# Two attention layers around a residual convolution on a style-normalised image

A Trainium2 kernel in raw Bass, and a series of changes to it. Each change is traced through the code, then its result is given.

`sp` streams the weights of two layers from HBM in slots of 2048 columns, 152 per layer, through `extra` (four slots) and the two eight-slot halves of `ring`. Each reload follows a wait on `slots_used`, which `pe` raises after the last matmul of a slot, and `pe` waits on `extra_landed` and `half_landed` before it reads a slot. The matmuls accumulate in eight PSUM banks; `act` copies banks out and evaluates table functions, `dve` does the softmax, statistics and image additions, and `pool` writes constants and applies gains. The last half loaded into `ring` comes in the pieces of `LAST_PIECES`, each with a semaphore of `last_landed`, and its result plus the residual gives the last four rows of each window. Those rows leave through `windows_last` and the others through `out`; counted semaphores order all engines.

## The inputs

The reference program's inputs, by name, type and shape:

~~~text
x: float32 [1, 16, 64, 64]
L0_conv_style: float32 [1, 16, 64, 64]
L1_conv_pn_g: float32 [1024]
L1_conv_pn_b: float32 [1024]
L1_conv_Wqk_p: float32 [1024, 2048]
L1_conv_Wv_p: float32 [1024, 1024]
L1_conv_conv_p_w: float32 [128, 1, 3, 3]
L1_conv_conv_p_b: float32 [128]
L1_conv_Wout_p: float32 [1024, 1024]
L1_conv_pln_g: float32 [1024]
L1_conv_pln_b: float32 [1024]
L1_conv_Wqk_w: float32 [1024, 2048]
L1_conv_wn_g: float32 [16384]
L1_conv_wn_b: float32 [16384]
L1_conv_Wv_w: float32 [16384, 1024]
L1_conv_conv_w_w: float32 [128, 1, 3, 3]
L1_conv_conv_w_b: float32 [128]
L1_conv_Wout_w: float32 [1024, 16384]
L2_conv_w1: float32 [16, 16, 3, 3]
L2_conv_b1: float32 [16]
L2_conv_w2: float32 [16, 16, 3, 3]
L2_conv_b2: float32 [16]
L3_conv_pn_g: float32 [1024]
L3_conv_pn_b: float32 [1024]
L3_conv_Wqk_p: float32 [1024, 2048]
L3_conv_Wv_p: float32 [1024, 1024]
L3_conv_conv_p_w: float32 [128, 1, 3, 3]
L3_conv_conv_p_b: float32 [128]
L3_conv_Wout_p: float32 [1024, 1024]
L3_conv_pln_g: float32 [1024]
L3_conv_pln_b: float32 [1024]
L3_conv_Wqk_w: float32 [1024, 2048]
L3_conv_wn_g: float32 [16384]
L3_conv_wn_b: float32 [16384]
L3_conv_Wv_w: float32 [16384, 1024]
L3_conv_conv_w_w: float32 [128, 1, 3, 3]
L3_conv_conv_w_b: float32 [128]
L3_conv_Wout_w: float32 [1024, 16384]
~~~

## The kernel

This version passes the check below. Parts that the changes do not touch are left out, as marked.

~~~python
from contextlib import ExitStack
import numpy as np
import concourse.bass as bass
from concourse import mybir
F32 = mybir.dt.float32
ALU = mybir.AluOpType
ACT = mybir.ActivationFunctionType
AX = mybir.AxisListType
P = 128
C, IMG = 16, 64
HEADS = 8
XM = P // C
NX8 = IMG // XM
WIN = 32
NWIN = (IMG // WIN) ** 2
TOK = (IMG // XM) ** 2
PD = XM * XM * C
KT = PD // P
WD = WIN * WIN * C
SLOT = 2048
QUARTER = 4
HALF = 8
TURN = 2 * HALF
BANK = 512
EPS = 1e-5
SCALE = float(P) ** -0.5
OFF = -1e30
N_QKP, N_VP, N_QKW, N_OUTP = PD * 2 * PD // (P * SLOT), PD * PD // (P * SLOT), PD * 2 * PD // (P * SLOT), PD * PD // (P * SLOT)
N_VW, N_OUTW = WD * PD // (P * SLOT), PD * WD // (P * SLOT)
S_QKP = 0
S_VP = S_QKP + N_QKP
S_QKW = S_VP + N_VP
S_OUTP = S_QKW + N_QKW
S_VW = S_OUTP + N_OUTP
S_OUTW = S_VW + N_VW
PER_LAYER = S_OUTW + N_OUTW
TURNS = N_VW // TURN
GROUP = PD // P
N_HALVES = (TURN + N_VW + N_OUTW) // HALF
assert TURNS * TURN == N_VW == N_OUTW and HALF == GROUP and S_VW == TURN + 2 * QUARTER
WIDE = 384
SPLIT = 4
LAST_PIECES = ((0, BANK, 0, SPLIT), (0, WIDE, SPLIT, 6), (0, WIDE, 6, 8), (WIDE, BANK, SPLIT, 7), (WIDE, BANK, 7, 8))
def piece_at(n):
    at = sum(4 * (c1 - c0) * (h1 - h0) for c0, c1, h0, h1 in LAST_PIECES[:n])
    c0, c1, h0, h1 = LAST_PIECES[n]
    return at, at + 4 * (c1 - c0) * (h1 - h0)
assert piece_at(len(LAST_PIECES) - 1)[1] == HALF * SLOT
CONST = {}
_at = 0
for _name, _n in (("blur", IMG), ("pool", 32), ("mask_p", TOK), ("band", 3 * XM), ("edge", 2),
                  ("mask_w", 32), ("spread", P), ("repeat", P)):
    CONST[_name] = (_at, _n)
    _at += _n
N_CONST = _at
C_LOW = CONST["mask_w"][0]
LOW = 32
V_WNG, V_WNB, V_PNG, V_PNB, V_PLG, V_PLB, V_CPB, V_CWB, V_CPW, V_CWW = 0, 128, 256, 264, 272, 280, 288, 289, 290, 299
N_VEC = 308
N_L2 = 2 * 9 * C + 2
N_TABLE = 2 * N_VEC + C_LOW
N_LOW = N_CONST - C_LOW + N_L2
def constants():
    c = np.zeros((P, N_CONST), np.float32)
    def put(name, a):
        c[:a.shape[0], CONST[name][0]:CONST[name][0] + a.shape[1]] = a
# ... lines 67 to 78 left out
    put("mask_p", np.where(np.equal.outer(np.tile(win, 2), win), 0.0, OFF))
    q = np.arange(32)
    put("mask_w", np.where(np.equal.outer(q // 4, q // 4), 0.0, OFF))
    put("spread", np.tile(np.equal.outer(q, place // 2 * 4 + win), (1, 2)))
# ... lines 83 to 86 left out
def build(nc, images, table_in, low_in, ends, halves, last, out, windows_last):
    with ExitStack() as ctx:
        def sb(name, *shape):
            return ctx.enter_context(nc.sbuf_tensor(name, list(shape), F32))
        def sem(name):
            return ctx.enter_context(nc.semaphore(name))
# ... lines 93 to 129 left out
        bank = [ctx.enter_context(nc.psum_tensor(f"bank{i}", [P, BANK], F32)) for i in range(8)]
        def cc(name, rows=P):
            a, n = CONST[name]
            if a >= C_LOW:
                return low[0:rows, a - C_LOW:a - C_LOW + n]
            return table[0:rows, 2 * N_VEC + a:2 * N_VEC + a + n]
# ... lines 136 to 141 left out
        def a3(i, n):
            return area[i][:, :].rearrange("p (a b) -> p a b", b=n)
# ... lines 144 to 181 left out
        l0_part = front[:, C * IMG:2 * C * IMG].rearrange("p (s n) -> p s n", s=2)
        l0_blur = front[:, 2 * C * IMG:2 * C * IMG + 4 * BANK].rearrange("p (s n) -> p s n", s=2)
        out_rows = extra[0:IMG, 0:2 * BANK]
        def slot_of(s):
            if s < QUARTER or S_VW - QUARTER <= s < S_VW:
                return extra[:, s % QUARTER * SLOT:(s % QUARTER + 1) * SLOT]
            at = (s - (QUARTER if s < S_VW else S_VW)) % TURN * SLOT
            return ring[:, at:at + SLOT]
        def used(L, s):
            return L * PER_LAYER + s
        def added(L, g=0):
            return L * (2 + 2 * TURNS) + 2 + g
        LAST = WIN - 4
        block = ctx.enter_context(nc.Block())
        @block.sync
        def _(sp):
            sp.dma_start(l0_in[:, :, :], images).then_inc(images_landed, 16)
            sp.dma_start(table[:, :], table_in).then_inc(table_landed, 16)
            def load_end(L, n):
                sp.dma_start(extra[:, :], ends[2 * L + n]).then_inc(extra_landed, 16)
            def load_half(L, t, b, lo=0, hi=HALF):
                sp.dma_start(ring[:, (b * HALF + lo) * SLOT:(b * HALF + hi) * SLOT],
                             halves[t * 2 + (L * N_HALVES + 2 + b)][:, lo * SLOT:hi * SLOT]).then_inc(half_landed[b], 16)
            for L in range(2):
                load_end(L, 0)
                if L == 0:
                    sp.dma_start(low[:, :], low_in).then_inc(low_landed, 16)
                if L:
                    sp.wait_ge(slots_used, used(L, -HALF))
                load_half(L, -1, 0)
                if L:
                    sp.wait_ge(slots_used, used(L, 0))
                else:
                    sp.wait_ge(image_turned, 1)
                load_half(L, -1, 1)
                sp.wait_ge(slots_used, used(L, QUARTER))
                load_end(L, 1)
                sp.wait_ge(slots_used, used(L, 2 * QUARTER))
                load_half(L, 0, 0, 0, QUARTER)
                sp.wait_ge(slots_used, used(L, 3 * QUARTER))
                load_half(L, 0, 0, QUARTER, HALF)
                sp.wait_ge(slots_used, used(L, 5 * QUARTER))
                load_half(L, 0, 1)
                with sp.Fori(1, 2 * TURNS - L) as t:
                    for b in range(2):
                        sp.wait_ge(slots_used, t * TURN + (used(L, S_VW) + b * HALF - HALF))
                        load_half(L, t, b)
            t = 2 * TURNS - 1
            sp.wait_ge(slots_used, used(1, S_VW) + t * TURN - HALF)
            load_half(1, t, 0)
            for n, landed in enumerate(last_landed):
                lo, hi = piece_at(n)
                sp.wait_ge(slots_used, used(1, S_VW) + t * TURN - HALF + (hi + SLOT - 1) // SLOT)
                sp.dma_start(ring[:, HALF * SLOT + lo:HALF * SLOT + hi], last[:, lo:hi]).then_inc(landed, 16)
            sp.wait_ge(rows_copied, 2)
            for wy in range(2):
                sp.dma_start(out[wy], out_rows[wy * WIN:wy * WIN + LAST, :]).then_inc(rows_stored, 16)
            sp.wait_ge(wide_copied, 1)
            sp.dma_start(windows_last[:, 0:WIDE], area[5][:, 0:WIDE]).then_inc(rows_stored, 16)
            sp.wait_ge(last_copied, 1)
            sp.dma_start(windows_last[:, WIDE:BANK], area[5][:, WIDE:BANK]).then_inc(last_stored, 16)
        @block.tensor
        def _(pe):
            mm = nc.tensor.matmul
            def turn(dst, src, rows=P):
                return mm(dst, src, ident[0:rows, 0:rows], start=True, stop=True, is_transpose=True)
            def half_there(L, t, b):
                fills = (N_HALVES // 2 + 1, N_HALVES // 2)[b]
                before = 1 if t is None else (3, 2)[b]
                pe.wait_ge(half_landed[b], (0 if t is None else t) * 16 + 16 * (L * fills + before))
            def first_there(L, s):
                if s in (0, S_VW - QUARTER):
                    pe.wait_ge(extra_landed, 16 * (2 * L + (2 if s else 1)))
                elif s in (QUARTER, QUARTER + HALF):
                    half_there(L, None, s // HALF)
            pe.wait_ge(blur_y_built, 1)
            pe.wait_ge(images_landed, 16)
            for pair in range(8):
                m = mm(bank[pair // 4][:, pair % 4 * P:pair % 4 * P + P], l0_in[:, 2 * pair:2 * pair + 2, :].rearrange("p c x -> p (c x)"),
                       blur_y, start=True, stop=True)
# ... lines 262 to 283 left out
            for x8 in range(NX8):
                for xh in range(2):
                    m = mm(bank[4][xh * 64:xh * 64 + 64, x8 * 64:x8 * 64 + 64], l0_blur[:, 1, x8 * 64:x8 * 64 + 64], ident[:, xh * 64:xh * 64 + 64],
                           start=True, stop=True)
            m.then_inc(image_turned, 1)
            pe.wait_ge(pads_zeroed, 1)
            pe.wait_ge(low_landed, 16)
            mm(bank[7][:, 0:N_L2], cc("repeat", C), l2[:, :], start=True, stop=True).then_inc(l2_repeated, 1)
            with pe.Fori(0, 2) as L:
                pe.wait_ge(image_ready, L + 1)
                mm(bank[0][:, :], ones, pixels, start=True, stop=True).then_inc(sums, 1)
                pe.wait_ge(py_ready, L + 1)
                pe.wait_ge(table_landed, 16)
# ... lines 297 to 300 left out
                pe.wait_ge(sq_ready, L + 1)
                mm(bank[0][:, :], ones, area[1][:, :], start=True, stop=True).then_inc(var_sums, 1)
                pe.wait_ge(pooled_copied, L + 1)
                mm(bank[2][:, 0:32], ones, pooled[:, :, :, :].rearrange("p a b c -> p (a b c)"), start=True, stop=True).then_inc(pool_sums, 1)
                pe.wait_ge(sqw_ready, L + 1)
                mm(bank[1][:, :], ones, area[3][:, :], start=True, stop=True).then_inc(var_sums, 1)
                pe.wait_ge(sqp_ready, L + 1)
                mm(bank[3][:, 128:160], ones, pooled_q[:, :, :].rearrange("p a b -> p (a b)"), start=True, stop=True).then_inc(var_sums, 1)
                fl = a3(0, TOK)
                pe.wait_ge(fl_ready, L + 1)
                for s in range(S_QKP, S_VP):
                    first_there(L, s)
                    w = slot_of(s).rearrange("p (m h b d) -> p m b h d", m=2, b=2, d=P)
                    for m2 in range(2):
                        for b in range(2):
                            m = mm(bank[4 + m2][b * 64:b * 64 + 64, :], fl[:, s - S_QKP, :], w[:, m2, b], start=(s == S_QKP), stop=(s == S_VP - 1))
                    m.then_inc(slots_used, 1)
                for s in range(S_VP, S_QKW):
                    first_there(L, s)
                    w = slot_of(s).rearrange("p (t h b d) -> p t b h d", t=2, b=2, d=P)
                    for t in range(2):
                        kt = 2 * (s - S_VP) + t
                        for b in range(2):
                            m = mm(bank[6][b * 64:b * 64 + 64, :], fl[:, kt, :], w[:, t, b], start=(kt == 0), stop=(kt == KT - 1))
                    m.then_inc(slots_used, 1)
                def qk_of_windows(lo, hi):
                    for s in range(lo, hi):
                        first_there(L, s)
                        w = slot_of(s)
                        for j in range(4):
                            m = mm(bank[7][32 * j:32 * j + 32, :], pooled_n[:, s - S_QKW, :], w[:, j * BANK:(j + 1) * BANK],
                                   start=(s == S_QKW), stop=(s == S_OUTP - 1))
                        m.then_inc(slots_used, 1)
                    return m
# ... lines 335 to 363 left out
                pe.wait_ge(wqkt_copied, L + 1)
                mm(bank[3][0:32, 256:288], wqk_t[:, 0, :], wqk_t[:, 1, :], start=True, stop=True).then_inc(wscores_ready, 1)
                pe.wait_ge(pf_ready, L + 1)
                for s in range(S_OUTP, S_VW):
                    first_there(L, s)
                    w = slot_of(s).rearrange("p (t f n) -> p t f n", t=2, f=2)
                    for t in range(2):
                        h = 2 * (s - S_OUTP) + t
                        for f in range(2):
                            m = mm(bank[4][f * 64:f * 64 + 64, :], a3(8, TOK)[:, h, :], w[:, t, f], start=(h == 0), stop=(h == HEADS - 1))
                    m.then_inc(slots_used, 1)
                pe.wait_ge(nds_ready, L + 1)
                mm(bank[3][:, 320:321], cc("spread", 32), wstat[:, 4:5], start=True, stop=True)
                turn(bank[3][0:32, 288:320], ww[:, 2, :], rows=32).then_inc(nds_turned, 1)
                mm(bank[0][:, :], zeros[:, :], area[9][:, :], start=True, stop=False)
                with pe.Fori(0, TURNS) as i:
                    for k in range(TURN):
                        if k % HALF == 0:
                            pe.wait_ge(staged, i * 2 + (2 * TURNS * L + k // 8 + 1))
                            half_there(L, i, k // HALF)
                        w = slot_of(S_VW + k).rearrange("p (j n) -> p j n", j=4)
                        for j in range(4):
                            at = k % 8 * 8 + j // 2 * 4
                            m = mm(bank[0][32 * j:32 * j + 4, :], stage[:, k // 8, at:at + 4], w[:, j], start=False, stop=False)
                        m.then_inc(slots_used, 1)
                mm(bank[0][:, :], zeros[:, :], area[9][:, :], start=False, stop=True).then_inc(wv_ready, 1)
                pe.wait_ge(outp_scaled, L + 1)
                for s8 in range(4):
# ... lines 392 to 399 left out
                pe.wait_ge(wvr_copied, L + 1)
                mm(bank[2][:, P:P + 32], wv_rows[:, :], nds_t[:, :], start=True, stop=True).then_inc(wattn_ready, 1)
                def group(L, i, g):
                    for h in range(GROUP):
                        if h == 0 and g == 0:
                            pe.wait_ge(wf_ready, L + 1)
                        if h == 0:
                            half_there(L, i + TURNS, g)
                        w = slot_of(S_OUTW + g * GROUP + h).rearrange("p (j n) -> p j n", j=4)
                        for j in range(4):
                            m = mm(bank[6 + g][32 * j:32 * j + 32, :], wf_t[:, h, :], w[:, j],
                                   start=(h == 0), stop=(h == GROUP - 1))
                        m.then_inc(slots_used, 1)
                    return m
                def turn_group(copied, g):
                    pe.wait_ge(group_copied, copied)
                    for s8 in range(4):
                        m = turn(bank[4 + g][:, s8 * P:s8 * P + P], area[4 + g][:, s8 * P:s8 * P + P])
                    m.then_inc(group_turned, 1)
# ... lines 419 to 422 left out
                with pe.If(L < 1):
                    def conv(n, src, dst):
                        def rows(dy, dx8):
                            return src[:, dy:dy + IMG, 1 + dx8:1 + dx8 + NX8]
                        mm(dst[:, :], taps[:, n, 0, :], rows(0, 0), start=True, stop=False)
                        for dy in range(3):
                            mm(dst[0:32, :], taps_edge[:, n, dy, 0, :], rows(dy, -1), start=False, stop=False)
                            mm(dst[96:128, :], taps_edge[:, n, dy, 1, :], rows(dy, 1), start=False, stop=False)
                        mm(dst[:, :], taps[:, n, 1, :], rows(1, 0), start=False, stop=False)
                        return mm(dst[:, :], taps[:, n, 2, :], rows(2, 0), start=False, stop=True)
                    pe.wait_ge(taps_built, 1)
                    pe.wait_ge(group_added, added(0, 2 * TURNS))
                    conv(0, image, bank[0]).then_inc(conv1_ready, 1)
                    pe.wait_ge(hidden_ready, 1)
                    conv(1, hidden, bank[1]).then_inc(conv2_ready, 1)
            def last_piece(n):
                c0, c1, h0, h1 = LAST_PIECES[n]
                lo, hi = piece_at(n)
                pe.wait_ge(last_landed[n], 16)
                w = ring[:, HALF * SLOT + lo:HALF * SLOT + hi].rearrange("p (h j n) -> p h j n", j=4, n=c1 - c0)
                for h in range(h0, h1):
                    for j in range(4):
                        dst = bank[6][32 * j:32 * j + 32, 0:c1 - c0] if c0 else bank[7][32 * j:32 * j + 32, c0:c1]
                        m = mm(dst, wf_t[:, h, :], w[:, h - h0, j], start=(h == (SPLIT if c0 else 0)), stop=(h == HEADS - 1))
                return m
            group(1, TURNS - 1, 0)
            last_piece(0)
            turn_group(4 * TURNS - 1, 0)
            last_piece(1)
            pe.wait_ge(group_added, added(1, 2 * TURNS - 1))
            for x8 in range(NX8):
                m = turn(bank[x8 // 4][0:IMG, x8 % 4 * P:x8 % 4 * P + P], pixels[:, :, x8])
                if x8 % 4 == 3:
                    m.then_inc(rows_turned, 1)
            pe.wait_ge(residual_ready, 1)
            for s8 in range(4):
                for j in range(4):
                    mm(bank[7][32 * j:32 * j + 32, s8 * P:s8 * P + P], residual[:, s8, j, :], ident, start=False, stop=False)
            last_piece(2).then_inc(wide_ready, 1)
            last_piece(3)
            last_piece(4).then_inc(narrow_ready, 1)
        @block.scalar
        def _(act):
            sc = nc.scalar
            act.wait_ge(table_landed, 16)
            act.wait_ge(blurs_zeroed, 1)
            for i in range(2):
                half = slice(i * IMG, i * IMG + IMG)
                m = sc.copy(blur_x[half, :, i * 32:i * 32 + 32].rearrange("p h (a b) -> p h a b", b=4),
                            cc("blur")[half].rearrange("p (a h b) -> p h a b", h=2, b=4))
            m.then_inc(blur_x_built, 1)
            act.wait_ge(pads_zeroed, 1)
            sc.activation(warm[:, 0:1], zeros[:, 0:1], ACT.Sqrt)
            act.wait_ge(blurred_y, 1)
            for i in range(2):
                m = sc.copy(l0_blur[:, 0, i * BANK:(i + 1) * BANK], bank[i][:, :])
            m.then_inc(blur_copied, 1)
            act.wait_ge(blurred_y2, 1)
            sc.copy(l0_blur[:, 1, 0:BANK], bank[2][:, :]).then_inc(blur2_copied, 1)
            for i in range(2):
                act.wait_ge(field_ready, 2 * i + 1)
                sc.activation(l0_part[:, i], bank[5 + i][:, :], ACT.Square).then_inc(mean_sq, 1)
            for i in range(2):
                act.wait_ge(l0_var, i + 1)
                sc.activation(l0_part[:, i], l0_part[:, i], ACT.Sqrt).then_inc(l0_std, 1)
            for L in range(2):
                act.wait_ge(centered, 2 * L + 1)
                sc.activation(area[1][:, :], area[0][:, :], ACT.Square).then_inc(sq_ready, 1)
                act.wait_ge(centered, 2 * L + 2)
                sc.activation(area[3][:, :], area[2][:, :], ACT.Square).then_inc(sqw_ready, 1)
                act.wait_ge(centered_pl, L + 1)
                sc.activation(pooled_q[:, :, :], pooled_c[:, :, :], ACT.Square).then_inc(sqp_ready, 1)
                for i, cols in enumerate((slice(0, TOK), slice(TOK, TOK + 8))):
                    act.wait_ge(var_ready, 2 * L + i + 1)
                    sc.activation(stats[:, 2, cols], stats[:, 1, cols], ACT.Sqrt).then_inc(std_ready, 1)
                if L == 0:
                    act.wait_ge(l2_repeated, 1)
                    sc.copy(l2_rep[:, :], bank[7][:, 0:N_L2]).then_inc(l2_rep_copied, 1)
                sc.activation(warm[:, 1:2], zeros[:, 0:1], ACT.Exp)
                act.wait_ge(slots_used, used(L, S_VP))
                sc.copy(area[4][:, :], bank[4][:, :]).then_inc(q_copied, 1)
                act.wait_ge(slots_used, used(L, S_QKW))
                sc.copy(area[6][:, :], bank[6][:, :]).then_inc(v_copied, 1)
                act.wait_ge(qkv_turned, 3 * L + 1)
                act.wait_ge(xwn_ready, L + 1)
                sc.copy(area[7][:, :], bank[0][:, :]).then_inc(qt_copied, 1)
                act.wait_ge(sub_ready, L + 1)
                sc.activation(area[4][:, 0:256], area[4][:, 0:256], ACT.Exp).then_inc(exp_ready, 1)
                act.wait_ge(slots_used, used(L, S_OUTP))
                sc.copy(area[5][:, :], bank[7][:, :]).then_inc(wqk_copied, 1)
                act.wait_ge(probs_turned, L + 1)
                sc.copy(area[7][:, 0:256], bank[4][:, 0:256]).then_inc(pt_copied, 1)
                act.wait_ge(wsub_ready, L + 1)
                sc.activation(ww[:, 0, :], ww[:, 0, :], ACT.Exp).then_inc(wexp_ready, 1)
                sc.activation(warm[:, 0:1], zeros[:, 0:1], ACT.Sqrt)
                with act.Fori(0, TURNS) as i:
                    for half in range(2):
                        act.wait_ge(slots_used, i * TURN + (used(L, S_VW) + 8 * half - 8))
                        sc.copy(stage[:, half, :], area[2][:, bass.ds(i * 128 + 64 * half, 64)]).then_inc(staged, 1)
                act.wait_ge(wv_ready, L + 1)
                act.wait_ge(probs_turned, L + 1)
                sc.copy(area[4][:, :], bank[0][:, :]).then_inc(wv_copied, 1)
                act.wait_ge(wv_turned, L + 1)
                act.wait_ge(outp_turned, L + 1)
                def copy_group(i, g):
                    act.wait_ge(slots_used, i * TURN + used(L, S_OUTW + GROUP * (g + 1)))
                    act.wait_ge(group_added, i * 2 + added(L, g - 1))
                    sc.copy(area[4 + g][:, :], bank[6 + g][:, :]).then_inc(group_copied, 1)
                with act.Fori(0, TURNS - L) as i:
                    for g in range(2):
                        copy_group(i, g)
                if L == 0:
                    act.wait_ge(conv1_ready, 1)
                    sc.activation(hidden[:, 1:IMG + 1, 1:NX8 + 1], bank[0][:, :].rearrange("p (y x) -> p y x", x=NX8), ACT.Relu,
                                  bias=l2_rep[:, N_L2 - 2:N_L2 - 1]).then_inc(hidden_ready, 1)
            copy_group(TURNS - 1, 0)
            act.wait_ge(rows_turned, 2)
            sc.copy(out_rows[:, BANK:2 * BANK], bank[1][0:IMG, :]).then_inc(rows_copied, 1)
            act.wait_ge(wide_ready, 1)
            sc.copy(area[5][:, :], bank[7][:, :]).then_inc(wide_copied, 1)
        @block.gpsimd
        def _(pool):
            g = nc.gpsimd
            g.memset(ones, 1.0).then_inc(ident_built, 1)
            pool.wait_ge(ident_built, 1)
            g.affine_select(ident, ones, [[1, P]], ALU.is_equal, 0.0, base=0, channel_multiplier=-1).then_inc(ident_built, 1)
            for buf in (image, hidden, v_pad, wv_pad, pooled_n, wf_t, taps_edge, zeros, area[9], conv_p, conv_w):
                shape = buf[tuple(slice(None) for _ in buf.shape)]
                m = g.memset(shape, 0.0)
            m.then_inc(pads_zeroed, 1)
            for L in range(2):
                vv = vec[:, L, :]
                pool.wait_ge(table_landed, 16)
                pool.wait_ge(centered, 2 * L + 1)
                if L:
                    pool.wait_ge(wv_ready, L)
                g.tensor_tensor(a3(8, TOK), a3(0, TOK), vv[:, V_PNG:V_PNG + 8].unsqueeze(2).to_broadcast([P, 8, TOK]), ALU.mult).then_inc(gained, 1)
                pool.wait_ge(centered, 2 * L + 2)
                g.tensor_tensor(a3(7, NWIN), a3(2, NWIN), vv[:, V_WNG:V_WNG + P].unsqueeze(2).to_broadcast([P, P, NWIN]), ALU.mult).then_inc(gained_w, 1)
            pool.wait_ge(rows_stored, 16 * 3)
            pool.wait_ge(last_stored, 16)
        @block.vector
        def _(dve):
            v = nc.vector
            steps = [0]
            def then(ins):
                steps[0] += 1
                ins.then_inc(dve_step, 1)
                dve.wait_ge(dve_step, steps[0])
            v.memset(blurs[:, :], 0.0).then_inc(blurs_zeroed, 1)
            dve.wait_ge(table_landed, 16)
            dve.wait_ge(blurs_zeroed, 1)
            for i in range(2):
                half = slice(i * IMG, i * IMG + IMG)
                m = v.tensor_copy(blur_y[half, half], cc("blur")[half])
            m.then_inc(blur_y_built, 1)
            dve.wait_ge(images_landed, 16)
            v.tensor_tensor(l0_sq[:, :, :], l0_in[:, :, :], l0_in[:, :, :], ALU.mult).then_inc(squared, 1)
            dve.wait_ge(blurred_y2, 1)
            v.tensor_copy(l0_blur[:, 1, BANK:2 * BANK], bank[3][:, :]).then_inc(blur2_copied, 1)
            mean_c = area[6][:, :]
            dve.wait_ge(mean_sq, 1)
            then(v.tensor_copy(mean_c, bank[5][:, :]))
            for i, (sq, fields) in enumerate(((7, 2), (0, 4))):
                dve.wait_ge(field_ready, fields)
                dve.wait_ge(mean_sq, i + 1)
                then(v.tensor_tensor(l0_part[:, i], bank[sq][:, :], l0_part[:, i], ALU.subtract))
                v.tensor_scalar(l0_part[:, i], l0_part[:, i], 0.0, None, ALU.max).then_inc(l0_var, 1)
                if i == 0:
                    dve.wait_ge(l0_std, 1)
# ... lines 593 to 600 left out
            v.tensor_tensor(l0_blur[:, 1, 0:BANK].rearrange("p (x8 xl c) -> p c x8 xl", xl=4, c=C),
                            work.rearrange("p (c x8 xl) -> p c x8 xl", c=C, xl=4),
                            bank[6][:, :].rearrange("p (c x8 xl) -> p c x8 xl", c=C, xl=4), ALU.add).then_inc(l0_done, 1)
            dve.wait_ge(image_turned, 1)
            dve.wait_ge(pads_zeroed, 1)
            v.tensor_copy(pixels, bank[4][:, :].rearrange("p (x y) -> p y x", x=NX8)).then_inc(image_ready, 1)
            def build_taps():
                dve.wait_ge(l2_rep_copied, 1)
                dve.wait_ge(low_landed, 16)
                band = cc("band").rearrange("p (d x) -> p d x", d=3)
                for n in range(2):
# ... lines 612 to 623 left out
                v.tensor_copy(tap_tmp[:, 0, 0:1], taps[:, 0, 0, 0:1]).then_inc(taps_built, 1)
            def softmax(L, x, part, subtracted, exp_done, shape, meanwhile=None):
                def wide(i):
                    return part[i].unsqueeze(len(shape) - 1).to_broadcast(shape) if len(shape) == 3 else part[i].to_broadcast(shape)
                then(v.tensor_reduce(part[0], x, AX.X, ALU.max))
                v.tensor_tensor(x, x, wide(0), ALU.subtract).then_inc(subtracted, 1)
                if meanwhile:
                    meanwhile()
                dve.wait_ge(exp_done, L + 1)
                then(v.tensor_reduce(part[1], x, AX.X, ALU.add))
                then(v.reciprocal(part[2], part[1]))
                return v.tensor_tensor(x, x, wide(2), ALU.mult)
            for L in range(2):
# ... lines 637 to 698 left out
                def conv_taps(lo, hi):
                    for n in range(lo, hi):
                        tap = taps9[n]
                        at = (2 + tap // 3 - 1) * 5 + tap % 3 - 1
                        src = flat[:, at:at + 159 * 5].rearrange("p (a b) -> p a b", b=5)[:, :, 0:4]
                        wt = vv[:, V_CPW + tap:V_CPW + tap + 1]
                        if n == 0:
                            then(v.tensor_scalar(conv_p[:, 0:159, 0:4], src, wt, vv[:, V_CPB:V_CPB + 1], ALU.mult, ALU.add))
                        else:
                            then(v.scalar_tensor_tensor(conv_p[:, 0:159, 0:4], src, wt, conv_p[:, 0:159, 0:4], ALU.mult, ALU.add))
# ... lines 709 to 742 left out
                then(v.scalar_tensor_tensor(ww[:, 3, :], i32, wstat[:, 3:4], ww[:, 0, :], ALU.mult, ALU.subtract))
                v.tensor_scalar(ww[:, 2, :], ww[:, 3, :], wstat[:, 6:7], None, ALU.mult).then_inc(nds_ready, 1)
                dve.wait_ge(nds_turned, L + 1)
                then(v.tensor_copy(diag_tok[:, :], bank[3][:, 320:321]))
                v.tensor_copy(nds_t[:, :], bank[3][0:32, 288:320]).then_inc(nds_copied, 1)
                dve.wait_ge(slots_used, used(L, S_VW))
                v.tensor_scalar(area[5][:, :], bank[4][:, :], diag_tok[:, 0:1], None, ALU.mult).then_inc(outp_scaled, 1)
                dve.wait_ge(wv_turned, L + 1)
                halves = bank[1][:, :].rearrange("p (h j w) -> p j h w", j=4, w=32)
                wvt = wv_t[:, :].rearrange("p (j h w) -> p j h w", j=2, w=4)
                then(v.tensor_copy(wvt, halves[:, 0:2, :, 0:4]))
                v.tensor_tensor(wvt, wvt, halves[:, 2:4, :, 0:4], ALU.add).then_inc(wvt_ready, 1)
                dve.wait_ge(wvt_ready, L + 1)
                then(v.tensor_copy(wv_pad[:, 2:26, :].rearrange("p (h y) x -> p h y x", y=3)[:, :, 0:2, 0:2], wv_t[:, :].rearrange("p (h y x) -> p h y x", y=2, x=2)))
# ... lines 757 to 768 left out
                v.tensor_tensor(wf_t[:, :, 0:4].rearrange("p h (y x) -> p h y x", x=2), bank[2][:, P:P + 32].rearrange("p (h y x) -> p h y x", y=2, x=2),
                                conv_w[:, :, :].rearrange("p (h y) x -> p h y x", y=3)[:, :, 0:2, 0:2], ALU.add).then_inc(wf_ready, 1)
                dve.wait_ge(outp_turned, L + 1)
                part = bank[5][:, :].rearrange("p (s f y w n) -> p f w y n s", s=4, f=2, y=8, w=2)
# ... lines 773 to 778 left out
                def add_group(i, g):
                    dve.wait_ge(group_turned, i * 2 + (2 * TURNS * L + g + 1))
                    grp = bank[4 + g][:, :].rearrange("p (s j w) -> p w j s", s=4, w=32)
                    for wy in range(2):
                        y = 1 + wy * WIN + 4 * g
                        rows = bass.ds(i * 8 + y, 4) if not isinstance(i, int) else slice(i * 8 + y, i * 8 + y + 4)
                        dst = image[:, rows, 1:1 + NX8].rearrange("p j (x s) -> p x j s", s=4)
                        m = v.tensor_tensor(dst, grp[:, 2 * wy:2 * wy + 2], dst, ALU.add)
                    m.then_inc(group_added, 1)
                if L == 1:
                    for wy in range(2):
                        y = wy * WIN + LAST
                        m = v.tensor_copy(residual.rearrange("p s j w -> p w j s")[:, 2 * wy:2 * wy + 2],
                                          pixels[:, y:y + 4, :].rearrange("p j (x s) -> p x j s", s=4))
                    m.then_inc(residual_ready, 1)
                with dve.Fori(0, TURNS - L) as i:
                    for g in range(2):
                        add_group(i, g)
                if L == 0:
                    dve.wait_ge(conv2_ready, 1)
                    v.scalar_tensor_tensor(pixels, bank[1][:, :].rearrange("p (y x) -> p y x", x=NX8), l2_rep[:, N_L2 - 1:N_L2], pixels,
                                           ALU.add, ALU.add).then_inc(image_ready, 1)
            add_group(TURNS - 1, 0)
            dve.wait_ge(rows_turned, 1)
            v.tensor_copy(out_rows[:, 0:BANK], bank[0][0:IMG, :]).then_inc(rows_copied, 1)
            dve.wait_ge(narrow_ready, 1)
            dve.wait_ge(wide_copied, 1)
            v.tensor_tensor(area[5][:, WIDE:BANK], bank[6][:, 0:BANK - WIDE], area[5][:, WIDE:BANK], ALU.add).then_inc(last_copied, 1)
def in_tiles(w, tiles):
    return w.reshape(-1, tiles, P, w.shape[1]).transpose(0, 2, 1, 3).reshape(-1, P, tiles * w.shape[1])
def kernel(**inputs):
    import concourse.bacc as bacc
    from concourse.bass_utils import run_bass_kernel_spmd
    def arr(name):
        return np.ascontiguousarray(inputs[name])
    nc = bacc.Bacc("TRN2", target_bir_lowering=False, num_devices=1, dynamic_dma_scratch_size=256)
    arrays = {}
    def dram(name, a):
        arrays[name] = np.ascontiguousarray(a)
        return nc.dram_tensor(name, a.shape, mybir.dt.from_np(a.dtype), kind="ExternalInput").ap()
    columns, first, rest = [], [], []
    for n in ("L1_conv", "L3_conv"):
        v = {k: arr(f"{n}_{k}") for k in ("pn_g", "pn_b", "pln_g", "pln_b", "conv_p_b", "conv_w_b", "conv_p_w", "conv_w_w", "wn_g", "wn_b")}
        columns += [v[k].reshape(P, P).T for k in ("wn_g", "wn_b")]
        columns += [v[k].reshape(-1, P).T for k in ("pn_g", "pn_b", "pln_g", "pln_b", "conv_p_b", "conv_w_b")]
        columns += [v[k].reshape(P, 9) for k in ("conv_p_w", "conv_w_w")]
        slots = np.concatenate([in_tiles(arr(f"{n}_{k}"), SLOT // arr(f"{n}_{k}").shape[1]) for k in ("Wqk_p", "Wv_p", "Wqk_w", "Wout_p")])
        first += [slots[a:a + QUARTER].transpose(1, 0, 2).reshape(1, P, -1) for a in (0, S_VW - QUARTER)]
        rest += [slots[a:a + HALF].transpose(1, 0, 2).reshape(1, P, -1) for a in (QUARTER, QUARTER + HALF)]
        rest += [in_tiles(arr(f"{n}_Wv_w"), HALF * SLOT // PD)]
        out_w = arr(f"{n}_Wout_w")
        rest += [in_tiles(out_w[:, at:at + SLOT], HALF) for at in range(0, WD, SLOT)]
    tail = out_w[:, WD - SLOT:].reshape(HEADS, P, 4, BANK)
    last = dram("last", np.concatenate([tail[h0:h1, :, :, c0:c1].transpose(1, 0, 2, 3).reshape(P, -1) for c0, c1, h0, h1 in LAST_PIECES], 1))
    ends, halves = dram("ends", np.concatenate(first)), dram("halves", np.concatenate(rest)[:-1])
    l2w = np.concatenate([arr(f"L2_conv_{k}").transpose(1, 2, 3, 0).reshape(C, 9 * C) for k in ("w1", "w2")]
                         + [arr(f"L2_conv_{k}").reshape(C, 1) for k in ("b1", "b2")], 1)
    images = dram("images", np.concatenate([arr("x")[0], arr("L0_conv_style")[0]], 1).transpose(1, 0, 2))
    const = constants()
    table = dram("table_in", np.concatenate(columns + [const[:, :C_LOW]], 1))
    low = dram("low_in", np.concatenate([const[:LOW, C_LOW:], np.pad(l2w, ((0, LOW - C), (0, 0)))], 1))
    out = nc.dram_tensor("out", (2, WIN - 4, IMG * C), F32, kind="ExternalOutput").ap()
    windows_last = nc.dram_tensor("windows_last", (P, WIN * C), F32, kind="ExternalOutput").ap()
    build(nc, images, table, low, ends, halves, last, out, windows_last)
    r = run_bass_kernel_spmd(nc, [arrays], core_ids=[0]).results[0]
    last = r["windows_last"].reshape(4, 32, WIN * C)[:, 0:NWIN].reshape(4, 2, 2, WIN, C).transpose(1, 0, 2, 3, 4).reshape(2, 4, IMG, C)
    rows = np.concatenate([r["out"].reshape(2, WIN - 4, IMG, C), last], 1)
    return np.ascontiguousarray(rows.reshape(IMG, IMG, C).transpose(2, 0, 1))[None]
~~~

## The check

Each version is built for the chip and then run in the instruction-level simulator with its race detector on. The run must end, and the outputs must be finite and agree with the reference within bounds. A version can fail by a data race (a PSUM bank conflict among them), a semaphore race, a deadlock, NaN or inf, wrong values, a read of memory that it has not written, or a refusal by the build. The simulator fills memory that was never written with NaN and refuses most reads of bytes that still belong to an earlier tile.

## Change 1, to the kernel above

~~~diff
--- before.py
+++ after.py
@@ -39,8 +39,7 @@
 N_HALVES = (TURN + N_VW + N_OUTW) // HALF
 assert TURNS * TURN == N_VW == N_OUTW and HALF == GROUP and S_VW == TURN + 2 * QUARTER
 WIDE = 384
-SPLIT = 4
-LAST_PIECES = ((0, BANK, 0, SPLIT), (0, WIDE, SPLIT, 6), (0, WIDE, 6, 8), (WIDE, BANK, SPLIT, 7), (WIDE, BANK, 7, 8))
+LAST_PIECES = ((0, WIDE, 0, 4), (0, WIDE, 4, 6), (0, WIDE, 6, 8), (WIDE, BANK, 0, 4), (WIDE, BANK, 4, 7), (WIDE, BANK, 7, 8))
 def piece_at(n):
     at = sum(4 * (c1 - c0) * (h1 - h0) for c0, c1, h0, h1 in LAST_PIECES[:n])
     c0, c1, h0, h1 = LAST_PIECES[n]
@@ -240,6 +239,8 @@
             sp.dma_start(windows_last[:, 0:WIDE], area[5][:, 0:WIDE]).then_inc(rows_stored, 16)
             sp.wait_ge(last_copied, 1)
             sp.dma_start(windows_last[:, WIDE:BANK], area[5][:, WIDE:BANK]).then_inc(last_stored, 16)
+            sp.wait_ge(last_stored, 16)
+            sp.wait_ge(rows_stored, 16 * 3)
         @block.tensor
         def _(pe):
             mm = nc.tensor.matmul
@@ -443,7 +444,7 @@
                 for h in range(h0, h1):
                     for j in range(4):
                         dst = bank[6][32 * j:32 * j + 32, 0:c1 - c0] if c0 else bank[7][32 * j:32 * j + 32, c0:c1]
-                        m = mm(dst, wf_t[:, h, :], w[:, h - h0, j], start=(h == (SPLIT if c0 else 0)), stop=(h == HEADS - 1))
+                        m = mm(dst, wf_t[:, h, :], w[:, h - h0, j], start=(h == 0 and c0 == 0), stop=(h == HEADS - 1))
                 return m
             group(1, TURNS - 1, 0)
             last_piece(0)
@@ -457,10 +458,14 @@
             pe.wait_ge(residual_ready, 1)
             for s8 in range(4):
                 for j in range(4):
-                    mm(bank[7][32 * j:32 * j + 32, s8 * P:s8 * P + P], residual[:, s8, j, :], ident, start=False, stop=False)
+                    if s8 < 3:
+                        mm(bank[7][32 * j:32 * j + 32, s8 * P:s8 * P + P], residual[:, s8, j, :], ident, start=False, stop=False)
+                    else:
+                        mm(bank[6][32 * j:32 * j + 32, 0:P], residual[:, s8, j, :], ident, start=True, stop=False)
             last_piece(2).then_inc(wide_ready, 1)
             last_piece(3)
-            last_piece(4).then_inc(narrow_ready, 1)
+            last_piece(4)
+            last_piece(5).then_inc(narrow_ready, 1)
         @block.scalar
         def _(act):
             sc = nc.scalar
@@ -539,7 +544,7 @@
             act.wait_ge(rows_turned, 2)
             sc.copy(out_rows[:, BANK:2 * BANK], bank[1][0:IMG, :]).then_inc(rows_copied, 1)
             act.wait_ge(wide_ready, 1)
-            sc.copy(area[5][:, :], bank[7][:, :]).then_inc(wide_copied, 1)
+            sc.copy(area[5][:, 0:WIDE], bank[7][:, 0:WIDE]).then_inc(wide_copied, 1)
         @block.gpsimd
         def _(pool):
             g = nc.gpsimd
@@ -559,8 +564,6 @@
                 g.tensor_tensor(a3(8, TOK), a3(0, TOK), vv[:, V_PNG:V_PNG + 8].unsqueeze(2).to_broadcast([P, 8, TOK]), ALU.mult).then_inc(gained, 1)
                 pool.wait_ge(centered, 2 * L + 2)
                 g.tensor_tensor(a3(7, NWIN), a3(2, NWIN), vv[:, V_WNG:V_WNG + P].unsqueeze(2).to_broadcast([P, P, NWIN]), ALU.mult).then_inc(gained_w, 1)
-            pool.wait_ge(rows_stored, 16 * 3)
-            pool.wait_ge(last_stored, 16)
         @block.vector
         def _(dve):
             v = nc.vector
@@ -802,8 +805,7 @@
             dve.wait_ge(rows_turned, 1)
             v.tensor_copy(out_rows[:, 0:BANK], bank[0][0:IMG, :]).then_inc(rows_copied, 1)
             dve.wait_ge(narrow_ready, 1)
-            dve.wait_ge(wide_copied, 1)
-            v.tensor_tensor(area[5][:, WIDE:BANK], bank[6][:, 0:BANK - WIDE], area[5][:, WIDE:BANK], ALU.add).then_inc(last_copied, 1)
+            v.tensor_copy(area[5][:, WIDE:BANK], bank[6][:, 0:BANK - WIDE]).then_inc(last_copied, 1)
 def in_tiles(w, tiles):
     return w.reshape(-1, tiles, P, w.shape[1]).transpose(0, 2, 1, 3).reshape(-1, P, tiles * w.shape[1])
 def kernel(**inputs):
~~~

The change cuts the last output piece into six column-and-row parts, accumulates the last 128 columns, residual included, wholly in `bank[6]`, copies them out without an add, and moves the final store waits from `pool` to `sp`. Two things are to be checked: whether `copy_group(TURNS - 1, 0)` has read `bank[6]` before the residual matmul starts there, and whether `last_landed` and its `slots_used` waits match `LAST_PIECES`.

`copy_group(TURNS - 1, 0)` gives increment 15 of `group_copied`: eight from layer 0, six from the three trips of layer 1, then this one. `turn_group(4 * TURNS - 1, 0)` waits for 15 and stands before the residual loop in `pe`, so `bank[6]` has been read. At `s8` = 3 the loop opens each 32-row quadrant of `bank[6]` once with `start=True`; the Trainium skill's page "PSUM — Partial Sum Buffer" limits the clearing to that bank and quadrant. Pieces 3 to 5 have `c0` = 384, so `start` is false and heads 0 to 7 add to the residual.

`sp` pairs entry n of `last_landed` with `piece_at(n)`, and `pe` waits on `last_landed[n]` with the same n. The pieces end at columns 6144, 9216, 12288, 14336, 15872 and 16384, so the waits are 280 plus 3, 5, 6, 7, 8 and 8. Slot k of that half is consumed at 281 + k, so only consumed slots are overwritten.

The two copies into `area[5]` write disjoint columns, and `sp` ends after 16 and 48, matching one and three stores.

Verdict: it passes the check.

Result: the version passed the check.

## Change 2, to the kernel above

~~~diff
--- before.py
+++ after.py
@@ -559,8 +559,6 @@
                 g.tensor_tensor(a3(8, TOK), a3(0, TOK), vv[:, V_PNG:V_PNG + 8].unsqueeze(2).to_broadcast([P, 8, TOK]), ALU.mult).then_inc(gained, 1)
                 pool.wait_ge(centered, 2 * L + 2)
                 g.tensor_tensor(a3(7, NWIN), a3(2, NWIN), vv[:, V_WNG:V_WNG + P].unsqueeze(2).to_broadcast([P, P, NWIN]), ALU.mult).then_inc(gained_w, 1)
-            pool.wait_ge(rows_stored, 16 * 3)
-            pool.wait_ge(last_stored, 16)
         @block.vector
         def _(dve):
             v = nc.vector
~~~

The change removes the two waits on `rows_stored` and `last_stored` that end the `pool` program. Two things are to be checked: whether every store to `out` and `windows_last` is known to have landed before the kernel ends, and whether the increments of `rows_stored` and `last_stored` are all complete before those semaphores are given up.

Four stores leave the kernel, all issued by `sp`. The two to `out` and the one to `windows_last[:, 0:WIDE]` raise `rows_stored` by 16 each, to 48. The one to `windows_last[:, WIDE:BANK]` raises `last_stored` to 16. The Trainium skill's page "DMA: Bandwidth & Descriptors" makes the full semaphore count the sign that the data has landed; issuing the DMA shows nothing of the kind. With the two lines gone, `sp` ends on the issue of its last store, and `pool` ends on its `gained_w` multiply.

For the semaphores, the ends of all five programs are printed. `pe` ends on `last_piece(4).then_inc(narrow_ready, 1)`, `act` on the copy that raises `wide_copied`, and `dve` on the add that raises `last_copied`. None waits on either store semaphore. No earlier wait could serve, because the last stores are issued only after `wide_copied` and `last_copied`, the final work of `act` and `dve`.

So 48 counts of `rows_stored` and 16 of `last_stored` arrive with no engine ordered after them, and the program can end while its outputs are in flight.

Verdict: it fails with a semaphore race.

Result: the version failed with a semaphore race.

~~~text
SemaphoreRace: The program ends on core 0 but no engine of the core is ordered after these semaphore increments. Wait for each on core 0 before the program ends (a plain Pool drain also waits for Pool's own DMAs):
  semaphore $118 last_stored: SP (I-160) (incremented it to 16)
  semaphore $139 rows_stored: SP (I-155) (incremented it to 16), SP (I-156) (incremented it to 32), SP (I-158) (incremented it to 48)
~~~

## Change 3, on top of change 1

~~~diff
--- before.py
+++ after.py
@@ -544,7 +544,7 @@
             act.wait_ge(rows_turned, 2)
             sc.copy(out_rows[:, BANK:2 * BANK], bank[1][0:IMG, :]).then_inc(rows_copied, 1)
             act.wait_ge(wide_ready, 1)
-            sc.copy(area[5][:, 0:WIDE], bank[7][:, 0:WIDE]).then_inc(wide_copied, 1)
+            sc.copy(area[5][:, :], bank[7][:, :]).then_inc(wide_copied, 1)
         @block.gpsimd
         def _(pool):
             g = nc.gpsimd
~~~

The change widens the last scalar copy from `bank[7]` to `area[5]` from the first `WIDE` columns to all 512. Two things are to be checked: whether the scalar copy and the vector copy that both write `area[5][:, WIDE:BANK]` are ordered by a semaphore, and whether the store to `windows_last[:, WIDE:BANK]` reads the values from `bank[6]`.

The widened `sc.copy(area[5][:, :], bank[7][:, :]).then_inc(wide_copied, 1)` starts after `wide_ready`, which `pe` raises on `last_piece(2)`. The vector copy writes `area[5][:, WIDE:BANK]` after `narrow_ready`, which `pe` raises on `last_piece(5)`. Between those pieces `pe` waits only on `last_landed`, never on `wide_copied`. From `add_group(TURNS - 1, 0)` on, `dve` waits only for `group_turned`, `rows_turned` and `narrow_ready`, all raised by `pe`. The wait on `wide_copied` belongs to `sp`. Both engines thus write columns 384 to 511 with no line ordering one write after the other. This is a data race on `area[5]`.

The store to `windows_last[:, WIDE:BANK]` comes after `sp`'s waits on `wide_copied` and `last_copied`, so it follows both writes. It carries the `bank[6]` sum only where the vector write landed last. If the scalar write lands last, it carries columns 384 to 511 of `bank[7]`, which piece 0 and the residual loop no longer write and which still hold the previous turn's group. The unordered writes come before that store, so the race is met first.

Verdict: it fails with a data race.

Result: the version failed with a data race.

~~~text
RaceCondition: Single-core race (core 0)
WRITE(area5) without proper synchronization with prior op WRITE(area5) which is Activation instruction #75, but this WRITE is only synchronized with Activation instructions through #73.
Prior Instruction I-1074 : ACT TensorCopy wait:S[wide_ready]>=1 out=[dt.float32@area5_set:[[512, 128], [1, 512]]] in=[dt.float32@bank7_set:[[512, 128], [1, 512]]]  update:S[wide_copied]++1
Current Instruction I-1658 : DVE TensorCopy wait:S[narrow_ready]>=1 out=[dt.float32@area5_set+384:[[512, 128], [1, 128]]] in=[dt.float32@bank6_set:[[512, 128], [1, 128]]]  update:S[last_copied]++1
~~~

## Change 4, on top of change 1

~~~diff
--- before.py
+++ after.py
@@ -805,7 +805,8 @@
             dve.wait_ge(rows_turned, 1)
             v.tensor_copy(out_rows[:, 0:BANK], bank[0][0:IMG, :]).then_inc(rows_copied, 1)
             dve.wait_ge(narrow_ready, 1)
-            v.tensor_copy(area[5][:, WIDE:BANK], bank[6][:, 0:BANK - WIDE]).then_inc(last_copied, 1)
+            dve.wait_ge(wide_copied, 1)
+            v.tensor_tensor(area[5][:, WIDE:BANK], bank[6][:, 0:BANK - WIDE], area[5][:, WIDE:BANK], ALU.add).then_inc(last_copied, 1)
 def in_tiles(w, tiles):
     return w.reshape(-1, tiles, P, w.shape[1]).transpose(0, 2, 1, 3).reshape(-1, P, tiles * w.shape[1])
 def kernel(**inputs):
~~~

The change replaces the final vector copy from `bank[6]` by a wait on `wide_copied` and an add of `bank[6]` to `area[5][:, WIDE:BANK]`. Two things are to be checked: whether `area[5][:, WIDE:BANK]` holds exactly the part of the sum that `bank[6]` lacks, and whether the waits on `narrow_ready` and `wide_copied` order the add after every write of its two inputs.

In the version it starts from, columns 384 to 511 of the last rows are summed wholly in `bank[6]`. The residual matmul at `s8` = 3 opens each quadrant with `start=True`, and pieces 3, 4 and 5 add heads 0 to 3, 4 to 6 and 7. `bank[6]` lacks nothing, so the second input of the add would have to be zero. The scalar copy there is `sc.copy(area[5][:, 0:WIDE], bank[7][:, 0:WIDE])` and leaves `area[5][:, WIDE:BANK]` alone. Its last writer is `sc.copy(area[4 + g][:, :], bank[6 + g][:, :])` with `g` = 1 on the third layer-1 trip. Those columns hold the previous turn's group, which belongs to other image rows, and the add puts it on top of a finished sum.

The waits do order the add. `narrow_ready` comes from the last matmul of piece 5, after every write to `bank[6]`. `wide_copied` comes from a scalar copy issued after that group copy on the strict FIFO of `act`. Nothing races and every byte read was written, but the last 128 columns stored to `windows_last` carry an extra term and are wrong.

Verdict: it gives wrong values.

Result: the version gave wrong values.

~~~text
output 0 (1, 16, 64, 64): relative error 6.904e-02 (under 2e-2 is asked for); farthest at (0, 8, 62, 30): -0.7662134170532227 for -2.6763951778411865
~~~
